# A change to a kernel

A Trainium2 kernel in raw Bass. Each change is traced through the code before it is run; then its result is given, and at the end why.

## The inputs

From the reference program:

~~~python
kernel_name = 'mk_hybrid_d1_jaxref_r8_883c7c'
~~~

The reference program's inputs, by name, type and shape:

~~~text
L0_attn_a_x: float32 [1, 2048, 128]
L0_attn_a_Wq: float32 [128, 128]
L0_attn_a_Wk: float32 [128, 128]
L0_attn_a_Wv: float32 [128, 128]
L0_attn_a_Wo: float32 [128, 128]
L0_attn_a_delta: float32 [128]
L0_attn_a_G1: float32 [128, 64]
L0_attn_a_G2: float32 [64, 128]
L0_attn_a_norm_w: float32 [128]
L0_attn_b_W_q: float32 [128, 128]
L0_attn_b_W_k: float32 [128, 128]
L0_attn_b_W_v: float32 [128, 128]
L0_attn_b_W_b: float32 [128, 4]
L0_attn_b_conv_w_q: float32 [128, 4]
L0_attn_b_conv_w_k: float32 [128, 4]
L0_attn_b_conv_w_v: float32 [128, 4]
L0_attn_b_fir_short_w: float32 [4, 32, 3]
L0_attn_b_fir_long_w: float32 [4, 32, 31]
L0_attn_b_W_fuse1: float32 [512, 256]
L0_attn_b_b_fuse1: float32 [256]
L0_attn_b_W_fuse2: float32 [256, 16]
L0_attn_b_b_fuse2: float32 [16]
L0_attn_b_others_log_tau: float32 [4]
L0_attn_b_norm_w: float32 [32]
L0_attn_b_W_o: float32 [128, 128]
L0_ffn_Wr: float32 [128, 16]
L0_ffn_br: float32 [16]
L0_ffn_W1: float32 [16, 128, 256]
L0_ffn_b1: float32 [16, 256]
L0_ffn_W2: float32 [16, 256, 128]
L0_ffn_b2: float32 [16, 128]
~~~

## The kernel

This version passes the check below. Parts that the changes do not touch are left out, as marked.

~~~python
from contextlib import ExitStack
import concourse.bass as bass
from concourse import mybir
ALU = mybir.AluOpType
ACT = mybir.ActivationFunctionType
AX = mybir.AxisListType.X
F32 = mybir.dt.float32
BF16 = mybir.dt.bfloat16
I32 = mybir.dt.int32
U32 = mybir.dt.uint32
P = 128
NT = 4
N = NT * P
CH = 32
NC = N // CH
LN_EPS = 1e-5
MAX_DECAY = 20.0
Z_MIN = -40.0
EXP_MIN = -80.0
def hybrid_kernel(nc, x, wq, wk, wv, wo, delta, g1, g2, norm_w, bwq, bwk, bwv, bwb, cwq, cwk, cwv, fir_s, fir_l,
                  wf1, bf1, wf2, bf2, log_tau, bnorm_w, bwo, wr, br, w1, b1, w2, b2, out):
    T = x.shape[1]
    NB = T // N
    E, _, HID = w1.shape
    HH = HID // P
    AH, AD = 2, 64
    BH, BD = 4, 32
    CAT = 3 * P
    TAPS = cwq.shape[1]
    HALO = TAPS - 1
    FS, FL = fir_s.shape[2], fir_l.shape[2]
    VHALO = FL - 1
    ctx = ExitStack()
    with ctx:
        def sb(name, shape, dt=F32):
            return ctx.enter_context(nc.sbuf_tensor(name, shape, dt))
        def sem(name):
            return ctx.enter_context(nc.semaphore(name))
        turn_sems = []
        def tsem(*names):
            made = [sem(n) for n in names]
            turn_sems.extend(made)
            return made
        bank = [ctx.enter_context(nc.psum_tensor(f"bank{i}", [P, 512], F32)) for i in range(8)]
        FH, FY = bank[0:2], bank[2]
        M0, M1, M2, M3 = M = bank[3:7]
        STATE = bank[7]
        X = sb("X", [P, T // P, P])
# ... lines 49 to 55 left out
        WC = sb("WC", [P, TAPS, CAT])
# ... lines 57 to 61 left out
        W1h, W1l = sb("W1h", [P, E, HID], BF16), sb("W1l", [P, E, HID], BF16)
# ... lines 63 to 71 left out
        ones = sb("ones", [1, P])
# ... lines 73 to 78 left out
        upneg, upinc = sb("upneg", [P, NT, P]), sb("upinc", [P, NT, P])
        same = sb("same", [P, P])
        lev = sb("lev", [P, 4, P])
        lev0 = sb("lev0", [P, P])
        zeros = sb("zeros", [P, P])
        class Norm:
            def __init__(self, s):
                self.st, self.mv = sb(f"st_{s}", [P, NT, 6]), sb(f"mv_{s}", [P, NT, 2])
                self.var, self.rstd = sb(f"var_{s}", [P, NT]), sb(f"rstd_{s}", [P, NT])
                self.xn = sb(f"xn_{s}", [P, NT, P])
                self.var_ready, self.rstd_ready, self.xn_ready = tsem(f"{s}_var", f"{s}_rstd", f"{s}_xn")
        fn, mn = Norm("moe"), Norm("mixer")
        xTf = sb("xTf", [P, N])
        xT = sb("xT", [P, HALO + N])
        scratch = sb("scratch", [P, 19 * 1024])
        used = [0]
        def cut(shape):
            n = 1
            for d in shape[1:]:
                n *= d
            v = scratch[:, used[0]:used[0] + n]
            used[0] += n
            names = "abc"[:len(shape) - 1]
            if len(names) > 1:
                v = v.rearrange(f"p ({' '.join(names)}) -> p {' '.join(names)}",
                                **{k: d for k, d in zip(names[1:], shape[2:])})
            return v
# ... lines 106 to 115 left out
        KV = cut([P, 4, NT, AD])
        AT = sb("AT", [P, AH, NT, P])
        SA = sb("SA", [P, NC + 1, AD])
# ... lines 119 to 128 left out
        comb, comb2 = sb("comb", [P, NT, E]), sb("comb2", [P, NT, E])
        cT = sb("cT", [E, N])
        h = sb("h", [P, 2, HH, N])
        W1f = h[:, :, :, :].rearrange("p a m n -> p (a m n)").rearrange("p (e n) -> p e n", n=HID)
        EH = E // 2
        used[0] = 0
        QB = CAT + BH
        thB = cut([P, NT, QB])
# ... lines 137 to 140 left out
        VK = cut([P, NT, BH, 2 * BD])
# ... lines 142 to 144 left out
        BA = cut([P, BH, NT, P])
        LT = cut([P, BH, NT, P])
# ... lines 147 to 150 left out
        used[0] = mark
        fsT, flT = cut([P, NT, P]), cut([P, NT, P])
        TT = sb("TT", [P, BH, NT, P])
        U, Wt = cut([P, NT, P]), cut([P, NT, P])
        wT = cut([P, N])
        ua = cut([P, NT, P])
        Sbd = sb("Sbd", [P, P])
# ... lines 158 to 165 left out
        m1_, m2_, m3_, m4_ = (BA[:, i, :, :] for i in range(4))
        assert used[0] <= scratch.shape[1]
        l_x, l_a, l_b, l_small, l_w1, l_w2 = (sem(n) for n in ("l_x", "l_a", "l_b", "l_small", "l_w1", "l_w2"))
        const_steps, consts, w1_split = sem("const_steps"), sem("consts"), sem("w1_split")
        s_rawT, s_rawTs, s_tap, s_tapT, s_tapS, s_b1T, s_itau = (
            sem(n) for n in ("s_rawT", "s_rawTs", "s_tap", "s_tapT", "s_tapS", "s_b1T", "s_itau"))
        zeroed, s_state0 = sem("zeroed"), sem("s_state0")
        stored, arrive, go = sem("stored"), sem("arrive"), (sem("go_even"), sem("go_odd"))
        vstep, mixer_done, moe_done, rms_var, rms_r = tsem("vector_steps", "mixer_done", "moe_done", "rms_var", "rms_r")
        f_xT, f_xTs, f_xl, f_lg, f_gap, f_th, f_comb, f_cT, f_cTs, f_b2, f_b2s, f_up, f_h, f_dn, f_acc = tsem(
            "f_xT", "f_xTs", "f_xl", "f_lg", "f_gap", "f_th", "f_comb", "f_cT", "f_cTs", "f_b2", "f_b2s", "f_up", "f_h",
            "f_dn", "f_acc")
        m_xT, m_xTs = tsem("m_xT", "m_xTs")
        a_proj, a_gate, a_g1s, a_vs, a_z, a_th, a_e, a_lnf, a_zl, a_k, a_q = tsem(
            "a_proj", "a_gate", "a_g1s", "a_vs", "a_z", "a_th", "a_e", "a_lnf", "a_zl", "a_k", "a_q")
        a_H, a_DT, a_D8, a_D16, a_D32, a_exps, a_q8, a_qk, a_ki = tsem(
# ... lines 182 to 201 left out
        def flat(t):
            return t[:, :, :].rearrange("p t d -> p (t d)")
        def tile(t, i):
            return t[:, i * P:(i + 1) * P]
        def heads(t):
            return t[:, :, :].rearrange("p t (h d) -> p (t h) d", d=BD)
        def spread(ap, n):
            return ap.unsqueeze(2).broadcast_to([P, ap.shape[1], n])
        x_dram = x[0].rearrange("(t p) d -> p t d", p=P)
        out_dram = out[0].rearrange("(t p) d -> p t d", p=P)
        MOE_STEPS = 5 + 4 * E + 2
        INV = 4 * BH + 2
        FIR_AT = 6
        GLA_PACE = [1, 1, 2, 4, 4, 6, 4, 4, 4, 4, 5, 5, 5, 4, 4, 4]
        DELTA_PACE = [1, 1, 2, 2, 2, 2, 3] + [1] * 4 + [1] * INV + [1, 1] + [1, 0] * NC + [1, 1, 1, 1, 1, 1, 1, 1, 1, 1]
        for pace in (GLA_PACE, DELTA_PACE):
            over = sum(pace) - (MOE_STEPS - 1)
            while over > 0:
                k = max(j for j in range(len(pace)) if pace[j])
                pace[k] -= 1
                over -= 1
        def turn(moe, gla, delta):
            mixer, pace = (gla, GLA_PACE) if gla else (delta, DELTA_PACE if delta else [])
            if moe:
                next(moe)
            for count in pace:
                next(mixer)
                for _ in range(count if moe else 0):
                    next(moe)
            for _ in range(MOE_STEPS - 1 - sum(pace) if moe else 0):
                next(moe)
            for rest in (moe, mixer):
                assert rest is None or next(rest, True), "steps left over"
        def turn_over(eng, parity):
            eng.drain().then_inc(arrive, 1)
            eng.wait_ge(go[parity], 1)
            eng.drain()
        def all_turns(eng, moe, gla, delta):
            turn(None, gla(0), None)
            turn_over(eng, 0)
            turn(moe(0), gla(1), None)
            turn_over(eng, 1)
            with eng.Fori(0, NB - 2) as i:
                turn(moe(i + 1), None, delta(i))
                turn_over(eng, 0)
                turn(moe(i), gla(i + 2), None)
                turn_over(eng, 1)
            turn(moe(NB - 1), None, delta(NB - 2))
            turn_over(eng, 0)
            turn(moe(NB - 2), None, delta(NB - 1))
            turn_over(eng, 1)
            turn(moe(NB - 1), None, None)
            eng.drain().then_inc(arrive, 1)
        block = ctx.enter_context(nc.Block())
        @block.sync
        def _(sp):
            sp.dma_start(X[:, :, :], x_dram).then_inc(l_x, 16)
            for t, src in ((Wq, wq), (Wk, wk), (Wv, wv), (Wo, wo), (G1, g1), (G2, g2)):
                sp.dma_start(t[:, :], src).then_inc(l_a, 16)
            col = "(p a) -> p a"
            sp.dma_start(deltac[:, :], delta.rearrange(col, a=1)).then_inc(l_a, 16)
            sp.dma_start(normc[:, :], norm_w.rearrange(col, a=1)).then_inc(l_a, 16)
            for i, (w, c) in enumerate(((bwq, cwq), (bwk, cwk), (bwv, cwv))):
                sp.dma_start(Wraw[:, i, :], w).then_inc(l_b, 16)
                sp.dma_start(cw[:, i, :], c).then_inc(l_b, 16)
            sp.dma_start(Wr[:, :], wr).then_inc(l_small, 16)
            sp.dma_start(brow[:, :], br.rearrange("(a n) -> a n", a=1)).then_inc(l_small, 16)
            sp.dma_start(b1rows[:, :], b1.rearrange("e (m h) -> (e m) h", h=P)).then_inc(l_small, 16)
            sp.dma_start(b2r[:, :], b2).then_inc(l_small, 16)
            sp.dma_start(bWb[:, :], bwb).then_inc(l_small, 16)
            sp.dma_start(bWo[:, :], bwo).then_inc(l_small, 16)
            sp.dma_start(firs[:, :], fir_s.rearrange("h d k -> (h d) k")).then_inc(l_small, 16)
            sp.dma_start(firl[:, :], fir_l.rearrange("h d k -> (h d) k")).then_inc(l_small, 16)
            sp.dma_start(Wf1[:, :, :], wf1.rearrange("(k p) n -> p k n", p=P)).then_inc(l_small, 16)
            sp.dma_start(Wf2[:, :, :], wf2.rearrange("(k p) n -> p k n", p=P)).then_inc(l_small, 16)
            for m in range(HH):
                sp.dma_start(bf1c[:, m:m + 1], bf1[m * P:(m + 1) * P].rearrange(col, a=1)).then_inc(l_small, 16)
            sp.dma_start(bf2row[:, :], bf2.rearrange("(a n) -> a n", a=1)).then_inc(l_small, 16)
            for i in range(BH):
                sp.dma_start(bnormc[i * BD:(i + 1) * BD, :], bnorm_w.rearrange(col, a=1)).then_inc(l_small, 16)
            sp.dma_start(itau[:, :], log_tau.rearrange("(a n) -> a n", a=1).broadcast_to([P, BH])).then_inc(l_small, 16)
            for i in range(2):
                if i:
                    sp.wait_ge(w1_split, i)
                sp.dma_start(W1f[:, :, :], w1[i * EH:(i + 1) * EH].rearrange("e d h -> d e h")).then_inc(l_w1, 16)
            def clear(parity):
                sp.wait_ge(arrive, 4)
                for first, count in turn_ranges:
                    sp.sem_clear(range(first, first + count))
                sp.sem_clear(arrive)
                sp.sem_clear(go[1 - parity])
                sp.sem_inc(go[parity], 1)
            def store(b):
                sp.wait_ge(moe_done, 1)
                sp.dma_start(out_dram[:, bass.ds(b * NT, NT), :], X[:, bass.ds(b * NT, NT), :]).then_inc(stored, 16)
            clear(0)
            clear(1)
            with sp.Fori(0, NB - 2) as i:
                clear(0)
                store(i)
                clear(1)
            clear(0)
            store(NB - 2)
            clear(1)
            store(NB - 1)
            sp.wait_ge(stored, 16 * NB)
        N_SMALL = 10 + HH + 1 + BH + 1
        @block.gpsimd
        def _(pool):
            steps = [0]
            def done(ins):
                steps[0] += 1
                ins.then_inc(const_steps, 1)
                pool.wait_ge(const_steps, steps[0])
            def keep(t, pattern, base, cm, fill=0.0, op=ALU.is_ge):
                done(pool.affine_select(out=t, in_=t, compare_op=op, fill=fill, base=base, pattern=pattern,
                                        channel_multiplier=cm))
            done(pool.memset(mhalf[:, :], -0.5))
            done(pool.memset(ones[:, :], 1.0))
            done(pool.memset(zeros[:, :], 0.0))
            done(pool.memset(ident[:, :], 0.0))
            keep(ident[:, :], [[-1, P]], 0, 1, 1.0, ALU.not_equal)
            done(pool.iota(iota_e[:, :].bitcast(I32), pattern=[[1, E]], base=0, channel_multiplier=0))
            done(pool.tensor_copy(iota_e[:, :], iota_e[:, :].bitcast(I32)))
            done(pool.memset(scan_on[:, :], 1.0))
            done(pool.memset(scan_on[:, :].rearrange("p (c i) -> p c i", i=CH)[:, :, 0:1], 0.0))
# ... lines 328 to 332 left out
                k = P // w
                keep(m[:, :, :], [[0, NT], [-w, k], [0, w // 2]], 0, 1)
                keep(m[:, :, :], [[0, NT], [w, k], [0, w // 2]], w // 2 - 1, -1)
            for m, v, s in ((upneg, -1.0, -1), (upinc, 1.0, 0)):
                done(pool.memset(m[:, :, :], v))
                keep(m[:, :, :], [[0, NT], [1, P]], s, -1)
                keep(m[:, :, :], [[0, NT], [-CH, P // CH], [0, CH]], 0, 1)
            done(pool.memset(same[:, :], 1.0))
            keep(same[:, :], [[-CH, P // CH], [0, CH]], 0, 1)
            keep(same[:, :], [[CH, P // CH], [0, CH]], CH - 1, -1)
            done(pool.memset(lev[:, :, :], 0.0))
            done(pool.memset(lev0[:, :], 0.0))
            for l in range(4):
                w = 4 << l
                left = lev[:, l, :].rearrange("p (k i) -> p k i", i=w)[:, :, 0:w // 2]
                done(pool.memset(left, 1.0))
                keep(left, [[-w, P // w], [0, w // 2]], -(w // 2), 1)
                keep(left, [[w, P // w], [0, w // 2]], w - 1, -1)
            right = lev0[:, :].rearrange("p (k i) -> p k i", i=2)[:, :, 1:2]
            done(pool.memset(right, 1.0))
            keep(right, [[-2, P // 2], [0, 1]], 0, 1)
            keep(right, [[2, P // 2], [0, 1]], 0, -1)
            pool.nop().then_inc(consts, 1)
            for i in range(2):
                half = slice(i * EH, (i + 1) * EH)
                pool.wait_ge(l_w1, 16 * (i + 1))
                done(pool.tensor_copy(W1h[:, half, :], W1f[:, :, :]))
                pool.tensor_tensor(W1l[:, half, :], W1f[:, :, :], W1h[:, half, :], ALU.subtract).then_inc(w1_split, 1)
            def power(out_, in_, n, waits, done_sem, value=1):
                pool.wait_ge(waits, value)
                pool.tensor_tensor(out_, in_, mhalf[:, 0:n], ALU.pow).then_inc(done_sem, 1)
            def norm(m):
                power(m.rstd[:, :], m.var[:, :], NT, m.var_ready, m.rstd_ready)
            def moe(b):
                norm(fn)
                for _ in range(MOE_STEPS):
                    yield
            def gla(b):
                norm(mn)
                for _ in range(len(GLA_PACE) - 1):
                    yield
                pool.wait_ge(a_k, 1)
                pool.wait_ge(a_q, 1)
                pool.wait_ge(a_exps, 2)
                pool.tensor_tensor(ki[:, :], ks[:, :], Et[:, :], ALU.mult).then_inc(a_ki, 1)
                pool.tensor_tensor(qi[:, :], qs[:, :], Ei[:, :], ALU.mult).then_inc(a_ki, 1)
                power(ssr[:, 0:8], ss[:, 0:8], 8, rms_var, rms_r)
                yield
            def delta(b):
                norm(mn)
                for _ in range(len(DELTA_PACE) - 1):
                    yield
                pool.tensor_copy(TT[:, :, :, :].rearrange("p h t i -> p (h t) i"),
                                 ident[:, :].unsqueeze(1).broadcast_to([P, BH * NT, P])).then_inc(b_ident, 1)
                power(ssr[:, 0:32], ss[:, 0:32], 32, b_ss, b_rn)
                pool.wait_ge(b_trs, 1)
                taps = [("odd", flB, firl, FL, i) for i in range(1, FL, 2)]
                for i in range(FS):
                    taps.insert(2 * i, ("short", fs, firs, FS, i))
                begun = []
                for k, (name, dst, w, n, i) in enumerate(taps):
                    src = vT[:, VHALO - (n - 1) + i:VHALO - (n - 1) + i + N]
                    if k > 1:
                        pool.wait_ge(pstep, 2 * k - 2)
                    if name in begun:
                        pool.tensor_scalar(tap[:, k % 2, :], src, w[:, i:i + 1], None, ALU.mult).then_inc(pstep, 1)
                        pool.wait_ge(pstep, 2 * k + 1)
                        pool.tensor_tensor(dst, dst, tap[:, k % 2, :], ALU.add).then_inc(pstep, 1)
                    else:
                        pool.tensor_scalar(dst, src, w[:, i:i + 1], None, ALU.mult).then_inc(pstep, 2)
                        begun.append(name)
                pool.wait_ge(pstep, 2 * len(taps))
                pool.drain().then_inc(b_fs, 1)
                power(ssr[:, 0:16], ss[:, 0:16], 16, rms_var, rms_r)
                yield
            all_turns(pool, moe, gla, delta)
        @block.scalar
        def _(act):
            for e0 in range(0, E, 4):
                act.dma_start(W2[:, e0:e0 + 4, :, :].rearrange("p e m n -> p (e m) n"),
                              w2[e0:e0 + 4].rearrange("e (m p) n -> p (e m) n", p=P)).then_inc(l_w2, 16)
            act.wait_ge(l_small, 16 * N_SMALL)
            act.activation(itau[:, :], itau[:, :], ACT.Exp, scale=-1.0).then_inc(s_itau, 1)
            act.wait_ge(s_rawT, 1)
            act.copy(WrawT[:, :, :].rearrange("p i d -> p (i d)"), M1[:, 0:3 * P]).then_inc(s_rawTs, 1)
            act.wait_ge(s_b1T, 1)
            act.copy(b1c[:, :], M3[:, 0:E * HH]).then_inc(s_rawTs, 1)
            for i in range(TAPS):
                act.wait_ge(s_tapT, i + 1)
                act.copy(WC[:, i, :], M2[:, 0:CAT]).then_inc(s_tapS, 1)
            def moe(b):
                yield
                act.wait_ge(f_xT, 1)
                act.copy(xTf[:, :], FH[0][:, :]).then_inc(f_xTs, 1)
                act.copy(xh[:, :], FH[0][:, :]).then_inc(f_xTs, 1)
                yield
                yield
                yield
                act.wait_ge(f_gap, 1)
                act.activation(th[:, :], gap[:, :], ACT.Tanh, scale=0.5).then_inc(f_th, 1)
                yield
                for e in range(E + 1):
                    if e < E:
                        for m in range(HH):
                            act.wait_ge(f_up, HH * e + m + 1)
                            if e >= 2 and m == 0:
                                act.wait_ge(f_dn, e - 1)
                            act.activation(h[:, e % 2, m, :], FH[m][:, :], ACT.Gelu,
                                           bias=b1c[:, e * HH + m:e * HH + m + 1]).then_inc(f_h, 1)
                            yield
                    if e == 1:
                        act.wait_ge(f_cT, 1)
                        act.copy(cT[:, :], FY[0:E, :]).then_inc(f_cTs, 1)
                        yield
                    if e:
                        yield
                        yield
                yield
            def norm_T():
                yield
                act.wait_ge(m_xT, 1)
                act.copy(xT[:, HALO:HALO + N], M0[:, :]).then_inc(m_xTs, 1)
            def gla(b):
                yield from norm_T()
                yield
                act.wait_ge(a_proj, 1)
                act.activation(thq[:, :], M1[:, :], ACT.Tanh, scale=0.5).then_inc(a_th, 1)
                act.wait_ge(a_proj, 3)
                act.copy(flat(va), M3[:, :]).then_inc(a_vs, 1)
                act.wait_ge(a_proj, 4)
                act.copy(g1T[:, :], M0[0:AD, :]).then_inc(a_g1s, 1)
                yield
                act.wait_ge(a_gate, 1)
                act.activation(flat(sg), M3[:, :], ACT.Tanh, scale=0.5).then_inc(a_th, 1)
                yield
                act.preload_act_table_set("natural_log_exp_and_others")
                act.wait_ge(a_z, 1)
                act.activation(ez[:, :], z[:, :], ACT.Exp, scale=-1.0).then_inc(a_e, 1)
                act.wait_ge(a_e, 1)
                act.activation(lnf[:, :], ez[:, :], ACT.Ln, bias=1.0).then_inc(a_lnf, 1)
                act.wait_ge(a_zl, 1)
                act.activation(ks[:, :], zl[:, :], ACT.Exp, scale=-1.0).then_inc(a_k, 1)
                act.wait_ge(a_H, 1)
                act.activation(Ei[:, :], H[:, :], ACT.Exp, scale=-1.0).then_inc(a_exps, 1)
                act.wait_ge(a_DT, 1)
                act.activation(Et[:, :], DT[:, :], ACT.Exp, scale=-1.0).then_inc(a_exps, 1)
                act.activation(Fd[:, :], H[:, CH - 1:N:CH], ACT.Exp, scale=-1.0).then_inc(a_exps, 1)
                act.wait_ge(a_D8, 1)
                act.activation(E8q[:, :], D8[:, :], ACT.Exp, scale=-1.0).then_inc(a_exps, 1)
                act.activation(E8k[:, :], D8[:, :], ACT.Exp).then_inc(a_exps, 1)
                act.wait_ge(a_D16, 2)
                act.activation(E16[:, :], D16[:, :], ACT.Exp, scale=-1.0).then_inc(a_exps, 1)
                act.wait_ge(a_D32, 2)
                act.activation(E32[:, :], D32[:, :], ACT.Exp, scale=-1.0).then_inc(a_exps, 1)
                yield
                yield
                yield
                yield
                act.wait_ge(a_kiT, 1)
                act.copy(flat(kt), M1[:, :]).then_inc(a_kts, 1)
                yield
                for c, bk in enumerate((M0, M2, M3, M1)):
                    act.wait_ge(a_KV, c + 1)
                    act.copy(KV[:, c, :, :].rearrange("p t d -> p (t d)"), bk[:, 0:NT * AD]).then_inc(a_KVs, 1)
                yield
                yield
                yield
                yield
                act.wait_ge(a_og, 1)
                act.activation(flat(osq), flat(og), ACT.Square).then_inc(a_osq, 1)
                yield
                act.wait_ge(a_oT, 1)
                act.activation(oT[:, :], M1[:, :], ACT.Copy, scale=normc[:, :]).then_inc(a_oTs, 1)
                yield
                yield
            def delta(b):
                yield from norm_T()
                yield
                for t in range(NT):
                    act.wait_ge(b_conv, t + 1)
                    act.activation(thB[:, t, :], M[(t + 1) % 4][:, 0:QB], ACT.Tanh, scale=0.5).then_inc(b_th, 1)
                    if t % 2:
                        yield
                act.copy(xT[:, 0:HALO], xT[:, N:N + HALO]).then_inc(b_halo, 1)
                act.wait_ge(b_s2, NT)
                act.activation(s2q[:, :, :], s2[:, :, 0:2 * P], ACT.Square).then_inc(b_sq, 1)
# ... lines 519 to 576 left out
                act.activation(oT[:, :], M1[:, :], ACT.Copy, scale=bnormc[:, :]).then_inc(b_oTs, 1)
                yield
                yield
            all_turns(act, moe, gla, delta)
        @block.tensor
        def _(pe):
            pe.wait_ge(consts, 1)
            pe.wait_ge(l_b, 16 * 6)
            for i in range(3):
# ... lines 586 to 602 left out
            def turn_tiles(dst, src, sig):
                for t in range(NT):
                    mm = pe.transpose(tile(dst, t), src[:, t, :], ident[:, :])
                mm.then_inc(sig, 1)
            xTn = xT[:, HALO:HALO + N]
            def moe(b):
                yield
                pe.wait_ge(fn.xn_ready, 1)
                turn_tiles(FH[0], fn.xn, f_xT)
                yield
                pe.wait_ge(f_xTs, 1)
                for t in range(NT):
                    o = FY[:, t * E:(t + 1) * E]
                    pe.matmul(o, tile(xTf, t), Wr[:, :], start=True, stop=False)
                    mm = pe.matmul(o, ones[:, :], brow[:, :], start=False, stop=True)
                mm.then_inc(f_lg, 1)
                yield
                yield
                yield
                pe.wait_ge(f_xTs, 2)
                pe.wait_ge(f_xl, 1)
                pe.wait_ge(w1_split, 2)
                pe.wait_ge(l_w2, 64)
                for e in range(E + 1):
                    if e < E:
                        for m in range(HH):
                            if e:
                                pe.wait_ge(f_h, HH * (e - 1) + m + 1)
                            o, c = FH[m][:, :], slice(m * P, (m + 1) * P)
                            pe.matmul(o, W1h[:, e, c], xh[:, :], start=True, stop=False)
                            pe.matmul(o, W1h[:, e, c], xl[:, :], start=False, stop=False)
                            pe.matmul(o, W1l[:, e, c], xh[:, :], start=False, stop=True).then_inc(f_up, 1)
                            yield
                    if e == 1:
                        pe.wait_ge(f_comb, 1)
                        for t in range(NT):
                            mm = pe.transpose(FY[0:E, t * P:(t + 1) * P], comb[:, t, :], ident[:, :])
                        mm.then_inc(f_cT, 1)
                        pe.wait_ge(f_cTs, 1)
                        for t in range(NT):
                            mm = pe.matmul(tile(FY, t), tile(cT, t), b2r[:, :], start=True, stop=True)
                        mm.then_inc(f_b2, 1)
                        yield
                    if e:
                        d = e - 1
                        pe.wait_ge(f_h, HH * e)
                        if d:
                            pe.wait_ge(f_acc, d)
                        else:
                            pe.wait_ge(f_b2s, 1)
                        for t in range(NT):
                            for m in range(HH):
                                mm = pe.matmul(tile(FY, t), tile(h[:, d % 2, m, :], t), W2[:, d, m, :],
                                               start=m == 0, stop=m == HH - 1)
                            if t == NT - 1:
                                mm.then_inc(f_dn, 1)
                            if t % 2:
                                yield
                yield
            def norm_T():
                yield
                pe.wait_ge(mn.xn_ready, 1)
                turn_tiles(M0, mn.xn, m_xT)
            def gla(b):
                yield from norm_T()
                yield
                pe.wait_ge(m_xTs, 1)
                pe.matmul(M1[:, :], Wq[:, :], xTn, start=True, stop=True).then_inc(a_proj, 1)
                pe.matmul(M2[:, :], Wk[:, :], xTn, start=True, stop=True).then_inc(a_proj, 1)
                for t in range(NT):
# ... lines 673 to 742 left out
                mm.then_inc(a_out, 1)
                yield
            def delta(b):
                yield from norm_T()
                yield
                pe.wait_ge(m_xTs, 1)
                for t in range(NT):
                    o = M[(t + 1) % 4]
                    for i in range(TAPS):
# ... lines 752 to 819 left out
                def hidden(k, m, src):
                    return pe.matmul((M3, M0)[m][:, :], Wf1[:, k, m * P:(m + 1) * P], src, start=k == 0, stop=k == 3)
# ... lines 822 to 877 left out
                    mm = pe.matmul(tile(M2, t), tile(oT, t), bWo[:, :], start=True, stop=True)
                mm.then_inc(b_out, 1)
                yield
            all_turns(pe, moe, gla, delta)
        @block.vector
        def _(dve):
            dve.memset(AT[:, :, :, :], 0.0)
# ... lines 885 to 895 left out
                ins.then_inc(s_tap, 1)
            dve.wait_ge(l_x, 16)
            dve.wait_ge(l_a, 16 * 8)
            dve.wait_ge(consts, 1)
            dve.wait_ge(l_small, 16 * N_SMALL)
            dve.wait_ge(s_itau, 1)
            dve.wait_ge(s_state0, 1)
            steps = [0]
            def step(ins):
                steps[0] += 1
                ins.then_inc(vstep, 1)
                return steps[0]
            def settle(k=None):
                dve.wait_ge(vstep, steps[0] if k is None else k)
            def xt(b, t):
                return X[:, bass.ds(b * NT + t, 1), :].rearrange("p a d -> p (a d)")
            def xblock(b):
                return X[:, bass.ds(b * NT, NT), :].rearrange("p t d -> p (t d)")
            def layer_norm(m, b):
                for t in range(NT):
                    step(dve.bn_stats(m.st[:, t, :], xt(b, t)))
                settle()
                for t in range(NT):
                    step(dve.bn_aggr(m.mv[:, t, :], m.st[:, t, :]))
                settle()
                dve.tensor_scalar(m.var[:, :], m.mv[:, :, 1], LN_EPS, None, ALU.add).then_inc(m.var_ready, 1)
                yield
                dve.wait_ge(m.rstd_ready, 1)
                for t in range(NT):
                    ins = dve.tensor_scalar(m.xn[:, t, :], xt(b, t), m.mv[:, t, 0:1], m.rstd[:, t:t + 1], ALU.subtract,
                                            ALU.mult)
                ins.then_inc(m.xn_ready, 1)
            def residual(sig, bk, b):
                dve.wait_ge(sig, 1)
                dve.tensor_tensor(xblock(b), xblock(b), bk[:, :], ALU.add).then_inc(mixer_done, 1)
            def rms_stats(width, sq):
# ... lines 932 to 941 left out
            def moe(b):
                steps[0] = 0
                yield from layer_norm(fn, b)
                yield
                dve.wait_ge(f_xTs, 2)
                dve.tensor_tensor(xl[:, :], FH[0][:, :], xh[:, :], ALU.subtract).then_inc(f_xl, 1)
                dve.wait_ge(fn.xn_ready, 1)
                step(dve.tensor_tensor(flat(acc), xblock(b), flat(fn.xn), ALU.add))
                yield
                dve.wait_ge(f_lg, 1)
                step(dve.tensor_copy(lg[:, :, :].rearrange("p t e -> p (t e)"), FY[:, 0:NT * E]))
                settle()
                for t in range(NT):
                    step(dve.max(top[:, t, :], lg[:, t, :]))
                settle()
                for t in range(NT):
                    step(dve.max_index(topi[:, t, :], top[:, t, :], lg[:, t, :]))
                dve.tensor_tensor(gap[:, :], top[:, :, 0], top[:, :, 1], ALU.subtract).then_inc(f_gap, 1)
                settle()
                step(dve.tensor_copy(topf[:, :, :], topi[:, :, :]))
                yield
                dve.wait_ge(f_th, 1)
                step(dve.tensor_scalar(wa[:, :], th[:, :], 0.5, 0.5, ALU.mult, ALU.add))
                step(dve.tensor_scalar(wb[:, :], th[:, :], -0.5, 0.5, ALU.mult, ALU.add))
                settle()
                for t in range(NT):
                    step(dve.tensor_scalar(comb[:, t, :], iota_e[:, :], topf[:, t, 0:1], wa[:, t:t + 1],
                                           ALU.is_equal, ALU.mult))
                    step(dve.tensor_scalar(comb2[:, t, :], iota_e[:, :], topf[:, t, 1:2], wb[:, t:t + 1],
                                           ALU.is_equal, ALU.mult))
                settle()
                dve.tensor_tensor(comb[:, :, :], comb[:, :, :], comb2[:, :, :], ALU.add).then_inc(f_comb, 1)
                dve.wait_ge(f_comb, 1)
                yield
                for e in range(E + 1):
                    if e > 1:
                        expert(b, e - 2)
                    if e < E:
                        yield
                        yield
                    if e == 1:
                        dve.wait_ge(f_b2, 1)
                        dve.tensor_tensor(flat(acc), flat(acc), FY[:, :], ALU.add).then_inc(f_b2s, 1)
                        yield
                    if e:
                        yield
                        yield
                expert(b, E - 1)
                yield
            def expert(b, d):
# ... lines 992 to 996 left out
                for t in range(NT):
                    ins = dve.scalar_tensor_tensor(acc[:, t, :] if d < E - 1 else xt(b, t), tile(FY, t),
                                                   comb[:, t, d:d + 1], acc[:, t, :], ALU.mult, ALU.add)
                ins.then_inc(f_acc if d < E - 1 else moe_done, 1)
            def gla(b):
                yield from layer_norm(mn, b)
                yield
                dve.wait_ge(a_proj, 2)
                dve.tensor_scalar(z[:, :], M2[:, :], deltac[:, :], Z_MIN, ALU.add, ALU.max).then_inc(a_z, 1)
                dve.wait_ge(a_th, 1)
                step(dve.tensor_scalar(thq[:, :], thq[:, :], 0.5, 0.5, ALU.mult, ALU.add))
# ... lines 1008 to 1024 left out
                HC = H[:, :].rearrange("p (k i) -> p k i", i=CH)
# ... lines 1026 to 1090 left out
                residual(a_out, M3, b)
                yield
            def delta(b):
                yield from layer_norm(mn, b)
                yield
                for t in range(NT):
                    dve.wait_ge(b_th, t + 1)
                    dve.scalar_tensor_tensor(s2[:, t, :], thB[:, t, 0:CAT], 1.0, M[(t + 1) % 4][:, 0:CAT], ALU.add,
# ... lines 1099 to 1236 left out
                yield
                residual(b_out, M2, b)
                yield
            all_turns(dve, moe, gla, delta)
_INS = ['L0_attn_a_x', 'L0_attn_a_Wq', 'L0_attn_a_Wk', 'L0_attn_a_Wv', 'L0_attn_a_Wo', 'L0_attn_a_delta', 'L0_attn_a_G1',
        'L0_attn_a_G2', 'L0_attn_a_norm_w', 'L0_attn_b_W_q', 'L0_attn_b_W_k', 'L0_attn_b_W_v', 'L0_attn_b_W_b',
        'L0_attn_b_conv_w_q', 'L0_attn_b_conv_w_k', 'L0_attn_b_conv_w_v', 'L0_attn_b_fir_short_w', 'L0_attn_b_fir_long_w',
        'L0_attn_b_W_fuse1', 'L0_attn_b_b_fuse1', 'L0_attn_b_W_fuse2', 'L0_attn_b_b_fuse2', 'L0_attn_b_others_log_tau',
        'L0_attn_b_norm_w', 'L0_attn_b_W_o', 'L0_ffn_Wr', 'L0_ffn_br', 'L0_ffn_W1', 'L0_ffn_b1', 'L0_ffn_W2', 'L0_ffn_b2']
def kernel(**inputs):
# ... lines 1247 to 1252 left out
    for name in _INS:
        a = _np.ascontiguousarray(inputs[name])
        arrays[f"in_{name}"] = a
        args.append(nc.dram_tensor(f"in_{name}", a.shape, _mybir.dt.from_np(a.dtype), kind="ExternalInput").ap())
    shape = inputs['L0_attn_a_x'].shape
    args.append(nc.dram_tensor("out_0", shape, _mybir.dt.float32, kind="ExternalOutput").ap())
# ... lines 1259 to 1262 left out
~~~

## The check

Each version is built for the chip and then run in the instruction-level simulator with its race detector on. The run must end, and the outputs must be finite and agree with the reference within bounds. A version can fail by a data race, a semaphore race, a deadlock, NaN or inf, wrong values, a read of memory that it has not written, or a refusal by the build. The simulator fills memory that was never written with NaN and refuses most reads of bytes that still belong to an earlier tile.

## Change 1, to the kernel above

~~~diff
--- before.py
+++ after.py
@@ -129,8 +129,6 @@
         comb, comb2 = sb("comb", [P, NT, E]), sb("comb2", [P, NT, E])
         cT = sb("cT", [E, N])
         h = sb("h", [P, 2, HH, N])
-        W1f = h[:, :, :, :].rearrange("p a m n -> p (a m n)").rearrange("p (e n) -> p e n", n=HID)
-        EH = E // 2
         used[0] = 0
         QB = CAT + BH
         thB = cut([P, NT, QB])
@@ -151,6 +149,9 @@
         used[0] = mark
         fsT, flT = cut([P, NT, P]), cut([P, NT, P])
         TT = sb("TT", [P, BH, NT, P])
+        EH = E // 2
+        W1f = [h[:, :, :, :].rearrange("p a m n -> p (a m n)").rearrange("p (e n) -> p e n", n=HID),
+               TT[:, :, :, :].rearrange("p a m n -> p (a m n)").rearrange("p (e n) -> p e n", n=HID)]
         U, Wt = cut([P, NT, P]), cut([P, NT, P])
         wT = cut([P, N])
         ua = cut([P, NT, P])
@@ -166,7 +167,7 @@
         m1_, m2_, m3_, m4_ = (BA[:, i, :, :] for i in range(4))
         assert used[0] <= scratch.shape[1]
         l_x, l_a, l_b, l_small, l_w1, l_w2 = (sem(n) for n in ("l_x", "l_a", "l_b", "l_small", "l_w1", "l_w2"))
-        const_steps, consts, w1_split = sem("const_steps"), sem("consts"), sem("w1_split")
+        const_steps, consts, w1_high, w1_split = (sem(n) for n in ("const_steps", "consts", "w1_high", "w1_split"))
         s_rawT, s_rawTs, s_tap, s_tapT, s_tapS, s_b1T, s_itau = (
             sem(n) for n in ("s_rawT", "s_rawTs", "s_tap", "s_tapT", "s_tapS", "s_b1T", "s_itau"))
         zeroed, s_state0 = sem("zeroed"), sem("s_state0")
@@ -175,7 +176,7 @@
         f_xT, f_xTs, f_xl, f_lg, f_gap, f_th, f_comb, f_cT, f_cTs, f_b2, f_b2s, f_up, f_h, f_dn, f_acc = tsem(
             "f_xT", "f_xTs", "f_xl", "f_lg", "f_gap", "f_th", "f_comb", "f_cT", "f_cTs", "f_b2", "f_b2s", "f_up", "f_h",
             "f_dn", "f_acc")
-        m_xT, m_xTs = tsem("m_xT", "m_xTs")
+        m_xT, = tsem("m_xT")
         a_proj, a_gate, a_g1s, a_vs, a_z, a_th, a_e, a_lnf, a_zl, a_k, a_q = tsem(
             "a_proj", "a_gate", "a_g1s", "a_vs", "a_z", "a_th", "a_e", "a_lnf", "a_zl", "a_k", "a_q")
         a_H, a_DT, a_D8, a_D16, a_D32, a_exps, a_q8, a_qk, a_ki = tsem(
@@ -212,45 +213,48 @@
         MOE_STEPS = 5 + 4 * E + 2
         INV = 4 * BH + 2
         FIR_AT = 6
-        GLA_PACE = [1, 1, 2, 4, 4, 6, 4, 4, 4, 4, 5, 5, 5, 4, 4, 4]
-        DELTA_PACE = [1, 1, 2, 2, 2, 2, 3] + [1] * 4 + [1] * INV + [1, 1] + [1, 0] * NC + [1, 1, 1, 1, 1, 1, 1, 1, 1, 1]
-        for pace in (GLA_PACE, DELTA_PACE):
-            over = sum(pace) - (MOE_STEPS - 1)
-            while over > 0:
-                k = max(j for j in range(len(pace)) if pace[j])
-                pace[k] -= 1
-                over -= 1
-        def turn(moe, gla, delta):
-            mixer, pace = (gla, GLA_PACE) if gla else (delta, DELTA_PACE if delta else [])
-            if moe:
-                next(moe)
+        GLA_PACE = [1, 1, 6, 5, 5, 5, 5, 5, 5, 4, 5, 4, 5, 4]
+        DELTA_PACE = [2, 2, 3, 2, 3] + [1] * 4 + [1] * INV + [1, 1] + [1, 0] * NC + [2, 2, 2, 2, 2, 1, 1, 1, 1, 1]
+        def turn(moe, mixer, pace, norm, late=False):
+            left = MOE_STEPS if moe else 0
+            def moe_steps(count):
+                nonlocal left
+                for _ in range(min(count, left)):
+                    next(moe)
+                    left -= 1
+            moe_steps(1)
             for count in pace:
                 next(mixer)
-                for _ in range(count if moe else 0):
-                    next(moe)
-            for _ in range(MOE_STEPS - 1 - sum(pace) if moe else 0):
-                next(moe)
-            for rest in (moe, mixer):
+                moe_steps(count)
+            if late:
+                moe_steps(left)
+            for _ in range(2 if norm else 0):
+                next(norm)
+                moe_steps(1)
+            moe_steps(left)
+            for rest in (moe, mixer, norm):
                 assert rest is None or next(rest, True), "steps left over"
         def turn_over(eng, parity):
             eng.drain().then_inc(arrive, 1)
             eng.wait_ge(go[parity], 1)
             eng.drain()
-        def all_turns(eng, moe, gla, delta):
-            turn(None, gla(0), None)
+        def all_turns(eng, moe, gla, delta, norm):
+            turn(None, None, [], norm(0))
             turn_over(eng, 0)
-            turn(moe(0), gla(1), None)
+            turn(None, gla(0, True), GLA_PACE, norm(1))
             turn_over(eng, 1)
+            turn(moe(0), gla(1), GLA_PACE, norm(0, True), late=True)
+            turn_over(eng, 0)
             with eng.Fori(0, NB - 2) as i:
-                turn(moe(i + 1), None, delta(i))
+                turn(moe(i + 1), delta(i), DELTA_PACE, norm(i + 2))
+                turn_over(eng, 1)
+                turn(moe(i), gla(i + 2), GLA_PACE, norm(i + 1))
                 turn_over(eng, 0)
-                turn(moe(i), gla(i + 2), None)
-                turn_over(eng, 1)
-            turn(moe(NB - 1), None, delta(NB - 2))
+            turn(moe(NB - 1), delta(NB - 2), DELTA_PACE, norm(NB - 1, True), late=True)
+            turn_over(eng, 1)
+            turn(moe(NB - 2), delta(NB - 1), DELTA_PACE, None)
             turn_over(eng, 0)
-            turn(moe(NB - 2), None, delta(NB - 1))
-            turn_over(eng, 1)
-            turn(moe(NB - 1), None, None)
+            turn(moe(NB - 1), None, [], None)
             eng.drain().then_inc(arrive, 1)
         block = ctx.enter_context(nc.Block())
         @block.sync
@@ -281,9 +285,7 @@
                 sp.dma_start(bnormc[i * BD:(i + 1) * BD, :], bnorm_w.rearrange(col, a=1)).then_inc(l_small, 16)
             sp.dma_start(itau[:, :], log_tau.rearrange("(a n) -> a n", a=1).broadcast_to([P, BH])).then_inc(l_small, 16)
             for i in range(2):
-                if i:
-                    sp.wait_ge(w1_split, i)
-                sp.dma_start(W1f[:, :, :], w1[i * EH:(i + 1) * EH].rearrange("e d h -> d e h")).then_inc(l_w1, 16)
+                sp.dma_start(W1f[i], w1[i * EH:(i + 1) * EH].rearrange("e d h -> d e h")).then_inc(l_w1, 16)
             def clear(parity):
                 sp.wait_ge(arrive, 4)
                 for first, count in turn_ranges:
@@ -294,15 +296,15 @@
             def store(b):
                 sp.wait_ge(moe_done, 1)
                 sp.dma_start(out_dram[:, bass.ds(b * NT, NT), :], X[:, bass.ds(b * NT, NT), :]).then_inc(stored, 16)
+            for parity in (0, 1, 0):
+                clear(parity)
+            with sp.Fori(0, NB - 2) as i:
+                clear(1)
+                store(i)
+                clear(0)
+            clear(1)
+            store(NB - 2)
             clear(0)
-            clear(1)
-            with sp.Fori(0, NB - 2) as i:
-                clear(0)
-                store(i)
-                clear(1)
-            clear(0)
-            store(NB - 2)
-            clear(1)
             store(NB - 1)
             sp.wait_ge(stored, 16 * NB)
         N_SMALL = 10 + HH + 1 + BH + 1
@@ -317,10 +319,11 @@
                 done(pool.affine_select(out=t, in_=t, compare_op=op, fill=fill, base=base, pattern=pattern,
                                         channel_multiplier=cm))
             done(pool.memset(mhalf[:, :], -0.5))
-            done(pool.memset(ones[:, :], 1.0))
-            done(pool.memset(zeros[:, :], 0.0))
             done(pool.memset(ident[:, :], 0.0))
             keep(ident[:, :], [[-1, P]], 0, 1, 1.0, ALU.not_equal)
+            done(pool.memset(zeros[:, :], 0.0))
+            done(pool.memset(ones[:, :], 1.0))
+            pool.nop().then_inc(consts, 1)
             done(pool.iota(iota_e[:, :].bitcast(I32), pattern=[[1, E]], base=0, channel_multiplier=0))
             done(pool.tensor_copy(iota_e[:, :], iota_e[:, :].bitcast(I32)))
             done(pool.memset(scan_on[:, :], 1.0))
@@ -333,42 +336,49 @@
                 k = P // w
                 keep(m[:, :, :], [[0, NT], [-w, k], [0, w // 2]], 0, 1)
                 keep(m[:, :, :], [[0, NT], [w, k], [0, w // 2]], w // 2 - 1, -1)
-            for m, v, s in ((upneg, -1.0, -1), (upinc, 1.0, 0)):
-                done(pool.memset(m[:, :, :], v))
-                keep(m[:, :, :], [[0, NT], [1, P]], s, -1)
-                keep(m[:, :, :], [[0, NT], [-CH, P // CH], [0, CH]], 0, 1)
-            done(pool.memset(same[:, :], 1.0))
-            keep(same[:, :], [[-CH, P // CH], [0, CH]], 0, 1)
-            keep(same[:, :], [[CH, P // CH], [0, CH]], CH - 1, -1)
-            done(pool.memset(lev[:, :, :], 0.0))
-            done(pool.memset(lev0[:, :], 0.0))
-            for l in range(4):
-                w = 4 << l
-                left = lev[:, l, :].rearrange("p (k i) -> p k i", i=w)[:, :, 0:w // 2]
-                done(pool.memset(left, 1.0))
-                keep(left, [[-w, P // w], [0, w // 2]], -(w // 2), 1)
-                keep(left, [[w, P // w], [0, w // 2]], w - 1, -1)
-            right = lev0[:, :].rearrange("p (k i) -> p k i", i=2)[:, :, 1:2]
-            done(pool.memset(right, 1.0))
-            keep(right, [[-2, P // 2], [0, 1]], 0, 1)
-            keep(right, [[2, P // 2], [0, 1]], 0, -1)
             pool.nop().then_inc(consts, 1)
-            for i in range(2):
-                half = slice(i * EH, (i + 1) * EH)
-                pool.wait_ge(l_w1, 16 * (i + 1))
-                done(pool.tensor_copy(W1h[:, half, :], W1f[:, :, :]))
-                pool.tensor_tensor(W1l[:, half, :], W1f[:, :, :], W1h[:, half, :], ALU.subtract).then_inc(w1_split, 1)
+            def delta_constants():
+                for m, v, s in ((upneg, -1.0, -1), (upinc, 1.0, 0)):
+                    done(pool.memset(m[:, :, :], v))
+                    keep(m[:, :, :], [[0, NT], [1, P]], s, -1)
+                    keep(m[:, :, :], [[0, NT], [-CH, P // CH], [0, CH]], 0, 1)
+                done(pool.memset(same[:, :], 1.0))
+                keep(same[:, :], [[-CH, P // CH], [0, CH]], 0, 1)
+                keep(same[:, :], [[CH, P // CH], [0, CH]], CH - 1, -1)
+                done(pool.memset(lev[:, :, :], 0.0))
+                done(pool.memset(lev0[:, :], 0.0))
+                for l in range(4):
+                    w = 4 << l
+                    left = lev[:, l, :].rearrange("p (k i) -> p k i", i=w)[:, :, 0:w // 2]
+                    done(pool.memset(left, 1.0))
+                    keep(left, [[-w, P // w], [0, w // 2]], -(w // 2), 1)
+                    keep(left, [[w, P // w], [0, w // 2]], w - 1, -1)
+                right = lev0[:, :].rearrange("p (k i) -> p k i", i=2)[:, :, 1:2]
+                done(pool.memset(right, 1.0))
+                keep(right, [[-2, P // 2], [0, 1]], 0, 1)
+                keep(right, [[2, P // 2], [0, 1]], 0, -1)
+                pool.nop().then_inc(consts, 1)
+            def w1_small():
+                for i in range(2):
+                    pool.wait_ge(w1_high, i + 1)
+                    pool.tensor_tensor(W1l[:, i * EH:(i + 1) * EH, :], W1f[i], W1h[:, i * EH:(i + 1) * EH, :],
+                                       ALU.subtract).then_inc(w1_split, 1)
             def power(out_, in_, n, waits, done_sem, value=1):
                 pool.wait_ge(waits, value)
                 pool.tensor_tensor(out_, in_, mhalf[:, 0:n], ALU.pow).then_inc(done_sem, 1)
-            def norm(m):
+            def rstd(m):
                 power(m.rstd[:, :], m.var[:, :], NT, m.var_ready, m.rstd_ready)
+            def norm(b, late=False):
+                rstd(mn)
+                yield
+                yield
             def moe(b):
-                norm(fn)
+                rstd(fn)
                 for _ in range(MOE_STEPS):
                     yield
-            def gla(b):
-                norm(mn)
+            def gla(b, first=False):
+                if first:
+                    delta_constants()
                 for _ in range(len(GLA_PACE) - 1):
                     yield
                 pool.wait_ge(a_k, 1)
@@ -376,10 +386,11 @@
                 pool.wait_ge(a_exps, 2)
                 pool.tensor_tensor(ki[:, :], ks[:, :], Et[:, :], ALU.mult).then_inc(a_ki, 1)
                 pool.tensor_tensor(qi[:, :], qs[:, :], Ei[:, :], ALU.mult).then_inc(a_ki, 1)
+                if first:
+                    w1_small()
                 power(ssr[:, 0:8], ss[:, 0:8], 8, rms_var, rms_r)
                 yield
             def delta(b):
-                norm(mn)
                 for _ in range(len(DELTA_PACE) - 1):
                     yield
                 pool.tensor_copy(TT[:, :, :, :].rearrange("p h t i -> p (h t) i"),
@@ -405,7 +416,7 @@
                 pool.drain().then_inc(b_fs, 1)
                 power(ssr[:, 0:16], ss[:, 0:16], 16, rms_var, rms_r)
                 yield
-            all_turns(pool, moe, gla, delta)
+            all_turns(pool, moe, gla, delta, norm)
         @block.scalar
         def _(act):
             for e0 in range(0, E, 4):
@@ -420,6 +431,10 @@
             for i in range(TAPS):
                 act.wait_ge(s_tapT, i + 1)
                 act.copy(WC[:, i, :], M2[:, 0:CAT]).then_inc(s_tapS, 1)
+            def w1_large():
+                for i in range(2):
+                    act.wait_ge(l_w1, 16 * (i + 1))
+                    act.copy(W1h[:, i * EH:(i + 1) * EH, :], W1f[i]).then_inc(w1_high, 1)
             def moe(b):
                 yield
                 act.wait_ge(f_xT, 1)
@@ -448,13 +463,12 @@
                         yield
                         yield
                 yield
-            def norm_T():
+            def norm(b, late=False):
                 yield
                 act.wait_ge(m_xT, 1)
-                act.copy(xT[:, HALO:HALO + N], M0[:, :]).then_inc(m_xTs, 1)
-            def gla(b):
-                yield from norm_T()
-                yield
+                act.copy(xT[:, HALO:HALO + N], M0[:, :])
+                yield
+            def gla(b, first=False):
                 act.wait_ge(a_proj, 1)
                 act.activation(thq[:, :], M1[:, :], ACT.Tanh, scale=0.5).then_inc(a_th, 1)
                 act.wait_ge(a_proj, 3)
@@ -484,6 +498,8 @@
                 act.activation(E16[:, :], D16[:, :], ACT.Exp, scale=-1.0).then_inc(a_exps, 1)
                 act.wait_ge(a_D32, 2)
                 act.activation(E32[:, :], D32[:, :], ACT.Exp, scale=-1.0).then_inc(a_exps, 1)
+                if first:
+                    w1_large()
                 yield
                 yield
                 yield
@@ -506,8 +522,6 @@
                 yield
                 yield
             def delta(b):
-                yield from norm_T()
-                yield
                 for t in range(NT):
                     act.wait_ge(b_conv, t + 1)
                     act.activation(thB[:, t, :], M[(t + 1) % 4][:, 0:QB], ACT.Tanh, scale=0.5).then_inc(b_th, 1)
@@ -577,7 +591,7 @@
                 act.activation(oT[:, :], M1[:, :], ACT.Copy, scale=bnormc[:, :]).then_inc(b_oTs, 1)
                 yield
                 yield
-            all_turns(act, moe, gla, delta)
+            all_turns(act, moe, gla, delta, norm)
         @block.tensor
         def _(pe):
             pe.wait_ge(consts, 1)
@@ -659,14 +673,12 @@
                             if t % 2:
                                 yield
                 yield
-            def norm_T():
+            def norm(b, late=False):
                 yield
                 pe.wait_ge(mn.xn_ready, 1)
                 turn_tiles(M0, mn.xn, m_xT)
-            def gla(b):
-                yield from norm_T()
-                yield
-                pe.wait_ge(m_xTs, 1)
+                yield
+            def gla(b, first=False):
                 pe.matmul(M1[:, :], Wq[:, :], xTn, start=True, stop=True).then_inc(a_proj, 1)
                 pe.matmul(M2[:, :], Wk[:, :], xTn, start=True, stop=True).then_inc(a_proj, 1)
                 for t in range(NT):
@@ -743,9 +755,6 @@
                 mm.then_inc(a_out, 1)
                 yield
             def delta(b):
-                yield from norm_T()
-                yield
-                pe.wait_ge(m_xTs, 1)
                 for t in range(NT):
                     o = M[(t + 1) % 4]
                     for i in range(TAPS):
@@ -878,7 +887,7 @@
                     mm = pe.matmul(tile(M2, t), tile(oT, t), bWo[:, :], start=True, stop=True)
                 mm.then_inc(b_out, 1)
                 yield
-            all_turns(pe, moe, gla, delta)
+            all_turns(pe, moe, gla, delta, norm)
         @block.vector
         def _(dve):
             dve.memset(AT[:, :, :, :], 0.0)
@@ -896,10 +905,7 @@
                 ins.then_inc(s_tap, 1)
             dve.wait_ge(l_x, 16)
             dve.wait_ge(l_a, 16 * 8)
-            dve.wait_ge(consts, 1)
-            dve.wait_ge(l_small, 16 * N_SMALL)
-            dve.wait_ge(s_itau, 1)
-            dve.wait_ge(s_state0, 1)
+            dve.wait_ge(consts, 2)
             steps = [0]
             def step(ins):
                 steps[0] += 1
@@ -925,6 +931,11 @@
                     ins = dve.tensor_scalar(m.xn[:, t, :], xt(b, t), m.mv[:, t, 0:1], m.rstd[:, t:t + 1], ALU.subtract,
                                             ALU.mult)
                 ins.then_inc(m.xn_ready, 1)
+            def norm(b, late=False):
+                if late:
+                    dve.wait_ge(moe_done, 1)
+                yield from layer_norm(mn, b)
+                yield
             def residual(sig, bk, b):
                 dve.wait_ge(sig, 1)
                 dve.tensor_tensor(xblock(b), xblock(b), bk[:, :], ALU.add).then_inc(mixer_done, 1)
@@ -998,9 +1009,7 @@
                     ins = dve.scalar_tensor_tensor(acc[:, t, :] if d < E - 1 else xt(b, t), tile(FY, t),
                                                    comb[:, t, d:d + 1], acc[:, t, :], ALU.mult, ALU.add)
                 ins.then_inc(f_acc if d < E - 1 else moe_done, 1)
-            def gla(b):
-                yield from layer_norm(mn, b)
-                yield
+            def gla(b, first=False):
                 dve.wait_ge(a_proj, 2)
                 dve.tensor_scalar(z[:, :], M2[:, :], deltac[:, :], Z_MIN, ALU.add, ALU.max).then_inc(a_z, 1)
                 dve.wait_ge(a_th, 1)
@@ -1091,8 +1100,6 @@
                 residual(a_out, M3, b)
                 yield
             def delta(b):
-                yield from layer_norm(mn, b)
-                yield
                 for t in range(NT):
                     dve.wait_ge(b_th, t + 1)
                     dve.scalar_tensor_tensor(s2[:, t, :], thB[:, t, 0:CAT], 1.0, M[(t + 1) % 4][:, 0:CAT], ALU.add,
@@ -1237,7 +1244,7 @@
                 yield
                 residual(b_out, M2, b)
                 yield
-            all_turns(dve, moe, gla, delta)
+            all_turns(dve, moe, gla, delta, norm)
 _INS = ['L0_attn_a_x', 'L0_attn_a_Wq', 'L0_attn_a_Wk', 'L0_attn_a_Wv', 'L0_attn_a_Wo', 'L0_attn_a_delta', 'L0_attn_a_G1',
         'L0_attn_a_G2', 'L0_attn_a_norm_w', 'L0_attn_b_W_q', 'L0_attn_b_W_k', 'L0_attn_b_W_v', 'L0_attn_b_W_b',
         'L0_attn_b_conv_w_q', 'L0_attn_b_conv_w_k', 'L0_attn_b_conv_w_v', 'L0_attn_b_fir_short_w', 'L0_attn_b_fir_long_w',
~~~

### Trace

1. The diff, hunk by hunk.
- W1f becomes two views, `h` and `TT`.
- Semaphore `w1_high` is added and `m_xTs` removed.
- GLA_PACE goes from 16 to 14 entries and DELTA_PACE loses two. `turn` takes a separate `norm` generator. `all_turns` gains a leading norm-only turn and swaps parities.
- SP issues both W1 loads with no wait between them, and its clears are reordered.
- Pool increments `consts` three times and moves the delta masks and W1l into `gla(0, True)`. The `rstd` call moves to `norm`.
- ACT gets `w1_large`, and its `norm` writes xT.
- PE `norm` writes M0, and the `m_xTs` waits go.
- DVE waits `consts` 2 and drops its waits on l_small, s_itau and s_state0. Its `norm` may wait `moe_done`. The layer_norm calls leave gla and delta.

2. W1f shapes. `pe.wait_ge(l_w2, 64)` with one DMA per four experts gives E = 16, so EH = 8. Two FH banks give HH = 2 and HID = 256. `h` holds 2·2·512 = 2048 floats and `TT` holds 4·4·128 = 2048, each 8 × 256. Both views fit. `TT` is its own tensor; its printed writer is Pool in delta, turns later. `h` is first written by moe(0), a turn after W1l is made. No overlap shows there.

3. Step counts. DVE moe yields 5 + 2 + 5 + 14·4 + 2 + 1 = 71 = MOE_STEPS. Each mixer loses exactly two yields (one inside layer_norm/norm_T, one after it), which matches the shorter paces. `norm` yields twice on all four engines. GLA_PACE sums to 60, and `min(count, left)` caps the rest. The generators end where the assertion wants them.

4. Parities. Engines turn over with 0, 1, 0, then (1, 0) per loop trip, then 1, 0. SP clears 0, 1, 0, then 1, store, 0 per trip, then 1, store, 0, store. `store(i)` sits in the turn that runs moe(i) for the second time. The two sides line up.

5. Block order. T0 is norm(0). T1 is gla(0), norm(1). T2 is moe(0), gla(1), norm(0, late). Trip i is moe(i+1), delta(i), norm(i+2), then moe(i), gla(i+2), norm(i+1). Block i+1 passed moe in the preceding turn, so norm reads the right X. In T2 moe(0) is the same turn; `late` drains the moe steps first and `dve.wait_ge(moe_done, 1)` closes that read. At the tail, norm(NB-1, late) follows moe(NB-1) likewise.

6. xT. norm writes only `xT[:, HALO:HALO + N]`, so the halo kept by delta survives the gla block between. PE's readers precede its transposes in program order, matmuls complete in order, and ACT waits `m_xT`. The next turn's readers are covered by `eng.drain().then_inc(arrive, 1)` and `go`.

7. Removed DVE waits. ACT waits `l_small` and writes itau before T0 ends, and the first mixer or moe runs after a turn-over. Whoever signals s_state0 is in the left-out lines; if it is one of the four engines, its setup precedes its arrive. The delta masks are made in T1 and first needed by a delta after T2. `consts` 2 covers iota_e and the earlier masks.

8. Is `act.wait_ge(l_w1, 16 * (i + 1))` sound at i = 0? The removed `sp.wait_ge(w1_split, i)` had kept the second load from being issued until the first half was consumed. Now both DMAs are in flight on one semaphore. The Trainium skill's DMA page says engines finish independently, and that a wait for 16·(k+1) can pass on the later DMA's increments before DMA k has landed. So 16 can be reached by a mixture while `h` is incomplete. This is a real semaphore race, provided ACT gets there; it lies behind `act.wait_ge(a_D32, 2)` in gla(0).

9. The DVE step counter. `step` does `steps[0] += 1` and increments `vstep`; `settle` waits for `vstep >= steps[0]`. `vstep` comes from `tsem`, so it belongs to `turn_sems`, and `clear` zeroes `turn_ranges` at every turn-over. Where is the Python count reset? The printed reset is `steps[0] = 0` at the head of DVE `moe(b)`. Before the change the only turn without moe was the first, where the count began at 0, and every later turn began with moe.

10. Run the new turns. T0, norm(0): four bn_stats give steps 4, settle waits 4; four bn_aggr give 8, settle waits 8. vstep is 8 and the turn completes. turn_over(0): SP clears the turn semaphores, so vstep = 0 while `steps[0]` = 8. T1 is `turn(None, gla(0, True), GLA_PACE, norm(1))`: no moe, so no reset. The first `step` in gla, on thq, makes steps[0] = 9 and vstep = 1. Any `settle()` from there waits for at least 9 with vstep eight behind. DVE is the only incrementer and is blocked on itself.

11. Could an unseen line save it? The tail of gla is partly left out, but the changed hunks add no reset. A reset in the old gla would have broken the count of a moe already begun in the same turn. Even if gla never settled, norm(1) settles after its bn_stats, asking for eight more than vstep can hold. `turn_ranges` is built in unprinted lines, yet passing code that restarts at 0 in each moe needs vstep cleared each turn. The hang stands.

12. Which comes first? ACT reaches `w1_large` only after a_H, a_DT, a_D8, a_D16 and a_D32, chained DVE results in gla(0). A settle among them stalls DVE first, so the l_w1 wait would not be reached. If that chain had no settle, the race of step 8 could be reported first, but the stall is certain on every schedule.

13. Weighing: the faults are the stale `steps[0]` across the norm-only turn, certain, and the shared `l_w1` wait, possible and later. The forecast is that DVE waits forever on `vstep` in the second turn and the other engines never all arrive.

Verdict before the run: it deadlocks (chance of passing: 3 in 100).

### Result

The version deadlocked.

~~~text
DeadlockException: Deadlock detected!
simulate(): machine quiescent with 60 timeline(s) still parked — deadlock:
  core 0 I-1588: parked on SemWait { wait: SyncWait { sync_type: semaphore, id: 167, ant_name: Some("a_q8"), wait_mode: sem_ge_imm, wait_value: Some(1), wait_reg: None }, receive_overhead_ns: 29 }
  core 0 I-257: parked on SemWait { wait: SyncWait { sync_type: semaphore, id: 159, ant_name: Some("a_k"), wait_mode: sem_ge_imm, wait_value: Some(1), wait_reg: None }, receive_overhead_ns: 8 }
  core 0 I-5351: parked on SemWait { wait: SyncWait { sync_type: semaphore, id: 129, ant_name: Some("vector_steps"), wait_mode: sem_ge_imm, wait_value: Some(9), wait_reg: None }, receive_overhead_ns: 7 }
[cut]
~~~

## Trying a fix

Steps 9 and 10 found it: I-5351 is the DVE wait for `vector_steps` >= 9, while `clear` zeroed it and `steps[0]` stayed 8. The count must restart in the turn without `moe`. Step 8's `l_w1` wait needs both loads' 32 increments.

~~~diff
--- before.py
+++ after.py
@@ -434,5 +434,5 @@
             def w1_large():
                 for i in range(2):
-                    act.wait_ge(l_w1, 16 * (i + 1))
+                    act.wait_ge(l_w1, 16 * 2)
                     act.copy(W1h[:, i * EH:(i + 1) * EH, :], W1f[i]).then_inc(w1_high, 1)
             def moe(b):
@@ -1011,4 +1011,6 @@
                 ins.then_inc(f_acc if d < E - 1 else moe_done, 1)
             def gla(b, first=False):
+                if first:
+                    steps[0] = 0
                 dve.wait_ge(a_proj, 2)
                 dve.tensor_scalar(z[:, :], M2[:, :], deltac[:, :], Z_MIN, ALU.add, ALU.max).then_inc(a_z, 1)
~~~

`gla(0, True)` opens the only later turn without `moe`, so its reset agrees with the cleared semaphore, and `norm(1)` counts on from there. Every other turn starts with `moe(b)`, which resets. The wait for 32 covers both loads into `h` and `TT` and no increment remains uncounted. The risk is a hidden reader of `M0`, `TT` or a setup value in left-out lines, now less guarded; the printed orders hold, so passing is likely. Chance of passing: 83 in 100.

The patched version passed the check.

The pass confirms that restarting the count ends the deadlock; no chip ran it. The forecast's "Every other turn starts with `moe(b)`" is false of the first, `norm(0)` alone, where the count begins at 0. No run tested the `l_w1` hunk alone, so that race is not proven by a run. Its wait for 32 holds the first copy until both loads land; one semaphore per load would keep that overlap.

## Why change 1 failed

A Python count that supplies the value of a wait must restart whenever its semaphore is cleared. The rule comes from the code, and a chip would hang too, since the wait can never be met. Before the change, the only turn without `moe` was the first, and every later one began with the reset.

The `l_w1` hazard is separate: a wait for part of the increments of two DMAs in flight on one semaphore can pass on a mixture. `sp.wait_ge(w1_split, i)` had kept the second load back.

The trace in hindsight. The verdict was right, and the recounts of steps 9 and 10 hold; they decided it. Step 11's "eight more than vstep can hold" also holds.

Step 9 relied on printed resets, and step 11 noted that the tail of `gla` and the lines that build `turn_ranges` are left out; the deadlock and the pass with the added reset agree with both readings. Step 7 left the source of `s_state0` open, and the pass does not name it. Step 12's question of order is settled by the message: a wait for `a_k` >= 1 is parked, and ACT increments `a_k` before it calls `w1_large()`, so ACT never reached the `l_w1` wait in that run. Step 8's `l_w1` fault follows from the code and is absent from the patched version, but no run showed it.

To carry over. When a change adds or reorders turns between which a semaphore is cleared, check that every Python counter whose value becomes a wait on that semaphore agrees with the cleared value at its first use in each turn that uses it, above all in turns that lack the generator holding the reset.
